# A change to a kernel

A Trainium2 kernel in Tile for eight cores. Each change is traced through the code before it is run; then its result is given, and at the end why.

## The inputs

From the reference program:

~~~python
kernel_name = 'mk_recurrent_d1_jaxref_r8_307a46'
~~~

The reference program's inputs, by name, type and shape, before any split over the cores:

~~~text
L0_attn_x: bfloat16 [2, 2048, 128]
L0_attn_cpe1_w: bfloat16 [128, 1, 3]
L0_attn_cpe1_b: bfloat16 [128]
L0_attn_norm1_g: bfloat16 [128]
L0_attn_norm1_b: bfloat16 [128]
L0_attn_in_w: bfloat16 [128, 128]
L0_attn_in_b: bfloat16 [128]
L0_attn_actp_w: bfloat16 [128, 128]
L0_attn_actp_b: bfloat16 [128]
L0_attn_dwc_w: bfloat16 [128, 1, 3]
L0_attn_dwc_b: bfloat16 [128]
L0_attn_qk_w: bfloat16 [128, 256]
L0_attn_qk_b: bfloat16 [256]
L0_attn_lepe_w: bfloat16 [128, 1, 3]
L0_attn_lepe_b: bfloat16 [128]
L0_attn_out_w: bfloat16 [128, 128]
L0_attn_out_b: bfloat16 [128]
L0_attn_cpe2_w: bfloat16 [128, 1, 3]
L0_attn_cpe2_b: bfloat16 [128]
L0_attn_norm2_g: bfloat16 [128]
L0_attn_norm2_b: bfloat16 [128]
L0_attn_fc1_w: bfloat16 [128, 512]
L0_attn_fc1_b: bfloat16 [512]
L0_attn_fc2_w: bfloat16 [512, 128]
L0_attn_fc2_b: bfloat16 [128]
L0_ffn_Wg: bfloat16 [8, 128]
L0_ffn_W1: bfloat16 [8, 256, 128]
L0_ffn_W2: bfloat16 [8, 256, 128]
L0_ffn_W3: bfloat16 [8, 128, 256]
~~~

## The kernel

This version passes the check below. Lines that stand in the diff are not repeated here, as marked.

~~~python
import contextlib
import numpy as np
import ml_dtypes
import concourse.bass as bass
import concourse.tile as tile
from concourse import mybir
from concourse.libnrt import PhysicalAddress, get_dma_mask_from_physical, logical_to_physical_core_id
BF = mybir.dt.bfloat16
F32 = mybir.dt.float32
ACTF = mybir.ActivationFunctionType
OP = mybir.AluOpType
NB = ml_dtypes.bfloat16
C_ID, C_CEN, C_HM, C_HM2, C_F9, C_E9, C_J = 0, 128, 256, 384, 528, 537, 546
KC = 548
def input_shard_spec():
    return {}
def _const_table():
    t = np.zeros((128, KC), np.float32)
    p = np.arange(128)
    t[:, C_ID:C_ID + 128] = np.eye(128)
    t[:, C_CEN:C_CEN + 128] = np.eye(128) - 1.0 / 128
    same = (p[:, None] // 8) == (p[None, :] // 8)
    t[:, C_HM:C_HM + 128] = same
    t[:, C_HM2:C_HM2 + 128] = same / 2048.0
    t[:, C_HM2 + 128:C_HM2 + 144] = (p[:, None] // 8 == np.arange(16)[None, :]) / 2048.0
    t[p, C_F9 + p % 8] = 1.0
    t[:, C_E9 + 8] = 1.0
    t[:, C_J] = 1.0 / 128
    return t.astype(NB)
def _ptab():
    t = np.zeros((8, 72, 664), np.float32)
    for me in range(8):
        for r in range(8):
            if r // 4 != me // 4:
                continue
            for i in range(8):
                t[me, r * 9 + i, i:128:8] = 1.0
            t[me, r * 9 + 8, 128:144] = 1.0
        for b in (0, 3):
            t[me, b, 144:664] = 1.0
            t[me, b + 1, 144 + 4] = 1.0 if me % 4 == 0 else 0.0
            t[me, b + 2, 144 + 515] = 1.0 if me % 4 == 3 else 0.0
    return t.astype(NB)
def _edge():
    t = np.zeros((8, 128, 5), np.float32)
    for me in range(8):
        ml = 0.0 if me % 4 == 0 else 1.0
        mr = 0.0 if me % 4 == 3 else 1.0
# ... lines 49 to 55 stand in the diff
    return t
def kernel(tc, ins, outs):
    nc = tc.nc
    A = lambda k: ins["L0_attn_" + k]
    x_in = A("x")[:, :, :].rearrange("b n c -> (b n) c")
    od = outs[0][:, :, :].rearrange("b n c -> (b n) c")
    ctab = nc.inline_tensor(_const_table(), name="ctab")
    ptab = nc.inline_tensor(_ptab(), name="ptab")
    btab = nc.inline_tensor(_edge(), name="btab")
    wscr = nc.dram_tensor("wscr", [8, 512], BF)
# ... lines 66 to 87 stand in the diff
        wdB = T("wdB", [128, 128, 3])
        inw = T("inw", [128, 128])
        actw = T("actw", [128, 128])
        qkw = T("qkw", [128, 256])
        wg = T("wg", [8, 128])
        w1o = T("w1o", [128, 2, 128])
        w2o = T("w2o", [128, 2, 128])
        w3o = T("w3o", [128, 256])
# ... lines 96 to 107 stand in the diff
            eng.dma_start(out=dst[i:i + 1, :], in_=A(k)[:, :, :].rearrange("c o k -> o (c k)"))
# ... lines 109 to 122 stand in the diff
        Y.dma_start(out=w3o[:], in_=ins["L0_ffn_W3"][bass.ds(pid, 1), :, :].rearrange("o d h -> (o d) h"))
        Y.dma_start(out=pt72[:], in_=ptab[bass.ds(pid, 1), :, :].rearrange("o p k -> (o p) k"))
        V.memset(qk2[:], 1.0)
        ones2 = T("ones2", [2, 264])
        V.memset(ones2[:], 1.0)
# ... lines 128 to 136 stand in the diff
        lw(G, "cpe1_w", wrowA, 0)
        lr(G, "cpe1_b")
# ... lines 139 to 166 stand in the diff
        V.scalar_tensor_tensor(out=nmr[:], in0=mv[:, 0:4, 0], scalar=-1.0, in1=rs0[:, 0:4], op0=OP.mult, op1=OP.mult)
        xnt = T("xnt", [128, 2, 2, 128])
        def xnt_v(cj):
            V.tensor_scalar(out=xnt[:, cj // 2, cj % 2, :], in0=xa[:, cj // 2, cj % 2, :], scalar1=mv[:, cj, 0:1], scalar2=rs0[:, cj:cj + 1], op0=OP.subtract, op1=OP.mult)
        def xnt_s(cj):
            S.activation(out=xnt[:, cj // 2, cj % 2, :], in_=xa[:, cj // 2, cj % 2, :], func=ACTF.Identity, bias=nmr[:, cj:cj + 1], scale=rs0[:, cj:cj + 1])
        xnt_s(2)
# ... lines 174 to 419 stand in the diff
        G.tensor_scalar(out=actg[:], in0=actw[:], scalar1=colA("norm1_g"), scalar2=1.0, op0=OP.mult, op1=OP.mult)
        for k in range(3):
# ... lines 422 to 441 stand in the diff
            eng.tensor_tensor(out=xws[e][:], in0=xo, in1=wB[:, e, :], op=OP.mult)
        ggs = {}
        def pf_mm(i):
            e, j = i // 2, i % 2
            gv = ggs.pop(i)[:].rearrange("q (c p j) -> q c j p", c=2, j=2)
            for cj in range(4):
                P.matmul(pf[:, cj, :], lhsT=gv[:, cj // 2, cj % 2, :], rhs=wall[:, e, 512 + j * 128:640 + j * 128],
                         start=(i == 0 and cj == 0), stop=(i == 15), skip_group_check=True)
        def step(i):
            e, j = i // 2, i % 2
            p1 = PX()
            P.matmul(p1[:], lhsT=wall[:, e, j * 128:(j + 1) * 128], rhs=xo, start=True, stop=True)
            s1 = wk.tile([128, 512], BF, name="s1")
            S.activation(out=s1[:], in_=p1[:], func=ACTF.Silu)
            p2 = PX()
            P.matmul(p2[:], lhsT=wall[:, e, 256 + j * 128:384 + j * 128], rhs=xws[e][:], start=True, stop=True)
            gg = wk.tile([128, 512], BF, name="gg")
            V.tensor_tensor(out=gg[:], in0=s1[:], in1=p2[:], op=OP.mult)
            ggs[i] = gg
            if i > 0:
                pf_mm(i - 1)
        kvb = T("kvb", [128, 144])
        a3 = T("a3", [128, 520])
        x2 = T("x2", [128, 520])
        qz = T("qz", [128, 520])
# ... lines 467 to 478 stand in the diff
            V.tensor_scalar(out=dn[:], in0=pd[:, 0:16 * m], scalar1=1e-6, scalar2=None, op0=OP.add)
            rz = T(f"rz{ci}", [128, m * 16])
            with nc.allow_low_precision("scale"):
                V.reciprocal(out=rz[:], in_=dn[:])
            rze = T(f"rze{ci}", [128, m, 16, 8])
            V.tensor_copy(out=rze[:].rearrange("p m h d -> p (m h) d"), in_=rz[:].unsqueeze(2).broadcast_to([128, m * 16, 8]))
# ... lines 485 to 491 stand in the diff
                o += 128 - a
# ... lines 493 to 506 stand in the diff
            S.activation(out=x2[:, c0:c0 + n], in_=p2[:, 0:n], func=ACTF.Identity, bias=bb[:, 11:12])
# ... lines 508 to 582 stand in the diff
            psos[c] = pso
            for j in range(2):
                o = pso[:, j * 128:(j + 1) * 128]
                for k in range(3):
                    b0 = 3 + 256 * c + k
                    P.matmul(o, lhsT=x2[:, b0:b0 + 256].rearrange("q (p j) -> q j p", j=2)[:, j, :], rhs=D2[k][:], start=(j == 0 and k == 0), stop=False, skip_group_check=True)
                P.matmul(o, lhsT=ones2[:, 0:128], rhs=fin2[:], start=False, stop=False, skip_group_check=True)
        def s_post(c):
# ... lines 591 to 608 stand in the diff
                        in_=ob[:, 256 * c:256 * c + 256].rearrange("p (j d) -> p j d", j=2))
            for arm in tc.SwitchCoreId([mybir.EngineType.Pool, mybir.EngineType.SP], n=128):
                r = arm.logical % 8
                base = arm.logical - r
                phys = [logical_to_physical_core_id(base + i, arm.node_id_4) for i in range(8)]
                if r:
                    to = PhysicalAddress.from_phys(phys[0], node_id=arm.node_id_4)
                    cc.remote_dma(every[:, r - 1, c, :], ob[:, 256 * c:256 * c + 256], remote_sem=cc.sems[2 + c],
                                  pid=to.pnc, routing_id=to.rid,
                                  dma_engine_mask=get_dma_mask_from_physical(phys[r], phys[0]))
                else:
                    inc = sum(bin(get_dma_mask_from_physical(phys[i], phys[0])).count("1") for i in range(1, 8))
                    cc.wait_inc(cc.sems[2 + c], inc, acquire=[every[:, :, c, :]])
                    Y.dma_start(out=od[512:4096, :].rearrange("(r c p j) d -> c p r (j d)", c=2, j=2, r=7)[c], in_=every[:, :, c, :])
~~~

## The check

Each version is built for the chip and then run in the instruction-level simulator with its race detector on. The run must end, and the outputs must be finite and agree with the reference within bounds. A version can fail by a data race, a semaphore race, a deadlock, NaN or inf, wrong values, a read of memory that it has not written, or a refusal by the build. The simulator fills memory that was never written with NaN and refuses most reads of bytes that still belong to an earlier tile. Tile gives a tile its slot at its first write; tiles of one tag take their slots in the order in which the code first writes them, while other ready work may be reordered; a deadlock over slots is found when the kernel is built. The race detector takes semaphore waits and drains, with what follows from them, as order. Queue order serves between TensorE's matmuls and transposes, except in the row-tile case below; on another engine it does not order a compute instruction's write after an earlier compute instruction's read, whatever the distance. It also counts as data races, when nothing orders them, two engines on one PSUM bank and 32-partition quadrant, reads included; two matmuls from different row tiles of one tiling mode into one bank and quadrant; and two Pool instructions in which different Q7 cores both read or both write the same 16 partitions, the cores being counted from each operand's start partition. A wait on an engine's compute instruction covers its earlier compute instructions. Most reads of SBUF or PSUM bytes last written under another tensor's name are refused, padding included.

## Change 1, to the kernel above

~~~diff
--- before.py
+++ after.py
@@ -49,7 +49,7 @@
         t[me, :, 0] = ml
         t[me, :, 1] = mr
         t[me, 0:4, 2] = ml
-        t[me, 4:8, 2] = mr
+        t[me, 32:36, 2] = mr
         t[me, :, 3:5] = 1.0
         t[me, 0:3, 3] = ml
         t[me, 125:128, 4] = mr
@@ -66,22 +66,25 @@
     with contextlib.ExitStack() as ctx:
         sb = ctx.enter_context(tc.sbuf_pool(name="sb", bufs=1))
         wk = ctx.enter_context(tc.sbuf_pool(name="wk", bufs=4))
-        ps = ctx.enter_context(tc.psum_pool(name="ps", bufs=4))
+        psw = ctx.enter_context(tc.psum_pool(name="psw", bufs=2))
+        psl = ctx.enter_context(tc.psum_pool(name="psl", bufs=2))
         pex = ctx.enter_context(tc.psum_pool(name="pex", bufs=3))
         pacc = ctx.enter_context(tc.psum_pool(name="pacc", bufs=1))
         T = lambda name, shape, dt=BF: sb.tile(shape, dt, name=name)
         V, S, P, G, Y = nc.vector, nc.scalar, nc.tensor, nc.gpsimd, nc.sync
-        def PS(n=512, dt=F32, parts=128):
-            return ps.tile([parts, n], dt, name="pst", tag="w", padded_shape=[128, 512 if dt == F32 else 1024])
-        def PX(n=512, dt=F32):
-            return pex.tile([128, n], dt, name="pxt", tag="e", padded_shape=[128, 512 if dt == F32 else 1024])
+        def ring(pool, tag):
+            def alloc(dt=F32):
+                n = 512 if dt == F32 else 1024
+                return pool.tile([128, n], dt, name="ps_" + tag, tag=tag)
+            return alloc
+        PW, PL, PX = ring(psw, "w"), ring(psl, "l"), ring(pex, "e")
         wall = T("wall", [128, 8, 768])
         all72 = T("all72", [72, 128])
         every = T("every", [128, 7, 2, 256])
         ctx.enter_context(tc.manual_schedule())
         cc = ctx.enter_context(tc.collective(replica_groups=[list(range(8))], shared_outs=[wall[:], all72[:], every[:]], sems=4))
         xa = T("xa", [128, 2, 2, 128])
-        xh = T("xh", [8, 128])
+        xh = T("xh", [36, 128])
         edge = T("edge", [128, 5], F32)
         pt72 = T("pt72", [72, 664])
         con = T("con", [128, KC])
@@ -96,12 +99,13 @@
         outw = T("outw", [128, 128])
         f1w = T("f1w", [128, 512])
         f2w = T("f2w", [128, 4, 128])
+        fc1r = T("fc1r", [1, 512])
         wrowA = T("wrowA", [2, 384])
         wrowB = T("wrowB", [2, 384])
         NA = ["cpe1_b", "norm1_g", "norm1_b", "in_b", "dwc_b"]
         NBR = ["actp_b", "lepe_b", "out_b", "cpe2_b", "norm2_g", "norm2_b"]
         rowsA = T("rowsA", [5, 128])
-        rowsB = T("rowsB", [10, 128])
+        rowsB = T("rowsB", [6, 128])
         qk2 = T("qk2", [2, 256])
         fin2 = T("fin2", [2, 128])
         def lw(eng, k, dst, i):
@@ -109,14 +113,17 @@
         def lr(eng, k):
             t, i = (rowsA, NA.index(k)) if k in NA else (rowsB, NBR.index(k))
             eng.dma_start(out=t[i:i + 1, :], in_=A(k)[None, :])
+        zz = T("zz", [128, 512])
+        V.memset(xh[:], 0.0)
+        V.memset(zz[:], 0.0)
+        pid = Y.partition_id()
+        Y.dma_start(out=xa[:], in_=x_in[bass.ds(pid * 512, 512), :].rearrange("(c p j) d -> p c j d", c=2, j=2))
         S.dma_start(out=con[:], in_=ctab[:, :])
         S.dma_start(out=inw[:], in_=A("in_w")[:, :])
         S.dma_start(out=wdB[:].rearrange("p c k -> p (c k)"), in_=A("dwc_w")[:, :, :].rearrange("c o k -> (o) (c k)").broadcast_to([128, 384]))
         S.dma_start(out=wg[:], in_=ins["L0_ffn_Wg"][:, :])
-        pid = Y.partition_id()
-        Y.dma_start(out=xa[:], in_=x_in[bass.ds(pid * 512, 512), :].rearrange("(c p j) d -> p c j d", c=2, j=2))
         Y.dma_start(out=xh[0:4, :], in_=x_in[bass.ds((pid * 512 + 4092) % 4096, 4), :])
-        Y.dma_start(out=xh[4:8, :], in_=x_in[bass.ds((pid * 512 + 512) % 4096, 4), :])
+        Y.dma_start(out=xh[32:36, :], in_=x_in[bass.ds((pid * 512 + 512) % 4096, 4), :])
         Y.dma_start(out=edge[:], in_=btab[bass.ds(pid, 1), :, :].rearrange("o p k -> (o p) k"))
         Y.dma_start(out=w1o[:], in_=ins["L0_ffn_W1"][bass.ds(pid, 1), :, :].rearrange("o (p j) d -> p (o j) d", j=2))
         Y.dma_start(out=w2o[:], in_=ins["L0_ffn_W2"][bass.ds(pid, 1), :, :].rearrange("o (p j) d -> p (o j) d", j=2))
@@ -128,9 +135,9 @@
         Y.dma_start(out=qkw[:], in_=A("qk_w")[:, :])
         Y.dma_start(out=qk2[0:1, :], in_=A("qk_b")[None, :])
         Y.dma_start(out=actw[:], in_=A("actp_w")[:, :])
-        Y.dma_start(out=rowsB[6:10, :], in_=A("fc1_b")[:].rearrange("(a b) -> a b", a=4))
         Y.dma_start(out=outw[:], in_=A("out_w")[:, :])
         Y.dma_start(out=f1w[:], in_=A("fc1_w")[:, :])
+        Y.dma_start(out=fc1r[:], in_=A("fc1_b")[None, :])
         Y.dma_start(out=f2w[:], in_=A("fc2_w")[:, :].rearrange("(k p) d -> p k d", p=128))
         Y.dma_start(out=fin2[0:1, :], in_=A("cpe2_b")[None, :])
         Y.dma_start(out=fin2[1:2, :], in_=A("fc2_b")[None, :])
@@ -139,28 +146,49 @@
         lw(G, "dwc_w", wrowA, 1)
         for n in ("norm1_g", "norm1_b", "in_b", "dwc_b"):
             lr(G, n)
+        lw(G, "lepe_w", wrowB, 0)
+        lw(G, "cpe2_w", wrowB, 1)
+        for n in ("actp_b", "lepe_b", "out_b", "cpe2_b", "norm2_g", "norm2_b"):
+            lr(G, n)
         ident = con[:, C_ID:C_ID + 128]
         cen = con[:, C_CEN:C_CEN + 128]
         half = T("half", [128, 8], F32)
         V.memset(half[:], -0.5)
         epsb = T("epsb", [128, 1], F32)
         V.memset(epsb[:], 1e-5)
-        m1 = T("m1", [128, 2], F32)
+        m1 = T("m1", [128, 1], F32)
         V.memset(m1[:], -1.0)
         mv = T("mv", [128, 5, 2], F32)
         V.memset(mv[:, 4, :], 1.0)
         warm = T("warm", [128, 1], F32)
         S.activation(out=warm[:], in_=epsb[:], func=ACTF.Sqrt)
+        pf = pacc.tile([128, 4, 128], F32, name="pf")
+        pfl = pf[:].rearrange("p a b -> p (a b)")
+        def keep(k, n=512):
+            for _ in range(k):
+                P.matmul(pfl[:, 0:n], lhsT=zz[:, 0:128], rhs=zz[:, 0:n], start=True, stop=True, skip_group_check=True)
+        keep(8)
         st = T("st", [128, 4, 6], F32)
-        sth = T("sth", [8, 6], F32)
+        sth = T("sth", [36, 6], F32)
         for cj in range(4):
             V.bn_stats(out=st[:, cj, :], in_=xa[:, cj // 2, cj % 2, :])
         for cj in range(4):
             V.bn_aggr(out=mv[:, cj, :], in_=st[:, cj, :])
         V.bn_stats(out=sth[:], in_=xh[:])
-        V.bn_aggr(out=mv[0:8, 4, :], in_=sth[:])
+        V.bn_aggr(out=mv[0:36, 4, :], in_=sth[:])
         sd = T("sd", [128, 5], F32)
         S.activation(out=sd[:], in_=mv[:, :, 1], func=ACTF.Sqrt, bias=epsb[:])
+        pxr = PX(BF)
+        for cj in range(4):
+            P.transpose(pxr[:, cj * 128:(cj + 1) * 128], xa[:, cj // 2, cj % 2, :], ident)
+        pr = PW(BF)
+        P.transpose(pr[:, 128:136], wg[:], ident[0:8, 0:8])
+        for k in range(3):
+            P.transpose(pr[:, 2 * k:2 * k + 2], wrowA[:].rearrange("w (c k) -> w k c", k=3)[:, k, :], ident[0:2, 0:2])
+        cwA = T("cwA", [128, 3, 2], F32)
+        V.tensor_copy(out=cwA[:].rearrange("p a b -> p (a b)"), in_=pr[:, 0:6])
+        wgT = T("wgT", [128, 8])
+        V.tensor_copy(out=wgT[:], in_=pr[:, 128:136])
         rs0 = T("rs0", [128, 5], F32)
         V.reciprocal(out=rs0[:], in_=sd[:])
         nmr = T("nmr", [128, 4], F32)
@@ -174,246 +202,237 @@
         xnt_s(3)
         xnt_v(0)
         xnt_v(1)
-        V.tensor_tensor(out=rs0[0:8, 4:5], in0=rs0[0:8, 4:5], in1=edge[0:8, 2:3], op=OP.mult)
-        xnh = T("xnh", [8, 128])
-        V.tensor_scalar(out=xnh[:], in0=xh[:], scalar1=mv[0:8, 4, 0:1], scalar2=rs0[0:8, 4:5], op0=OP.subtract, op1=OP.mult)
-        pr = PS(1024, BF)
-        for k in range(3):
-            P.transpose(pr[:, 2 * k:2 * k + 2], wrowA[:].rearrange("w (c k) -> w k c", k=3)[:, k, :], ident[0:2, 0:2])
+        V.tensor_tensor(out=rs0[0:36, 4:5], in0=rs0[0:36, 4:5], in1=edge[0:36, 2:3], op=OP.mult)
+        V.tensor_scalar(out=cwA[:, 1, 0:1], in0=cwA[:, 1, 0:1], scalar1=1.0, scalar2=None, op0=OP.add)
+        xnh = T("xnh", [36, 128])
+        V.tensor_scalar(out=xnh[:], in0=xh[:], scalar1=mv[0:36, 4, 0:1], scalar2=rs0[0:36, 4:5], op0=OP.subtract, op1=OP.mult)
         xr = T("xr", [128, 4, 128])
-        pxr = PX(1024, BF)
-        for cj in range(4):
-            P.transpose(pxr[:, cj * 128:(cj + 1) * 128], xa[:, cj // 2, cj % 2, :], ident)
-        cwA = T("cwA", [128, 3, 2], F32)
-        V.tensor_copy(out=cwA[:].rearrange("p a b -> p (a b)"), in_=pr[:, 0:6])
-        V.tensor_scalar(out=cwA[:, 1, 0:1], in0=cwA[:, 1, 0:1], scalar1=1.0, scalar2=None, op0=OP.add)
-        D1c, D1, DL, D2c, D2 = ([T(f"{n}{k}", [128, 128]) for k in range(3)] for n in ("D1c", "D1", "DL", "D2c", "D2"))
-        for k in range(3):
-            V.tensor_scalar(out=D1c[k][:], in0=cen, scalar1=cwA[:, k, 0:1], scalar2=None, op0=OP.mult)
+        S.copy(out=xr[:].rearrange("p a b -> p (a b)"), in_=pxr[:, 0:512])
+        wmine = T("wmine", [128, 768])
+        pwt = PX(BF)
+        w3v = w3o[:].rearrange("d (p j) -> d j p", j=2)
+        for j in range(2):
+            P.transpose(pwt[:, j * 128:(j + 1) * 128], w1o[:, j, :], ident)
+        for j in range(2):
+            P.transpose(pwt[:, 256 + j * 128:384 + j * 128], w2o[:, j, :], ident)
+        prA = PW(BF)
+        P.transpose(prA[:, 0:5], rowsA[:], ident[0:5, 0:5])
         xn = T("xn", [128, 520])
-        xnv = xn[:, 4:516].rearrange("q (c p j) -> q c j p", c=2, j=2)
-        pt = PS(1024, BF)
-        for cj in range(4):
+        pt = PL(BF)
+        for cj in (0, 2, 1, 3):
             P.transpose(pt[:, cj * 128:(cj + 1) * 128], xnt[:, cj // 2, cj % 2, :], ident)
-        P.transpose(pt[:, 512:520], xnh[:], ident[0:8, 0:8])
-        S.copy(out=xnv[:, 0], in_=pt[:, 0:256].rearrange("q (j p) -> q j p", j=2))
-        V.tensor_copy(out=xnv[:, 1], in_=pt[:, 256:512].rearrange("q (j p) -> q j p", j=2))
-        V.tensor_copy(out=xn[:, 0:4], in_=pt[:, 512:516])
-        V.tensor_copy(out=xn[:, 516:520], in_=pt[:, 516:520])
-        prA = PS(1024, BF)
-        P.transpose(prA[:, 0:5], rowsA[:], ident[0:5, 0:5])
+        P.transpose(pt[:, 512:516], xnh[0:4, :], ident[0:4, 0:4])
+        P.transpose(pt[:, 516:520], xnh[32:36, :], ident[32:36, 32:36])
         c16A = T("c16A", [128, 5])
         cA = T("cA", [128, 5], F32)
         V.tensor_copy(out=c16A[:], in_=prA[:, 0:5])
         V.tensor_copy(out=cA[:], in_=prA[:, 0:5])
         colA = lambda n: cA[:, NA.index(n):NA.index(n) + 1]
-        pb = PS()
+        D1c, D1, DL, D2c, D2 = ([T(f"{n}{k}", [128, 128]) for k in range(3)] for n in ("D1c", "D1", "DL", "D2c", "D2"))
+        for k in range(3):
+            V.tensor_scalar(out=D1c[k][:], in0=cen, scalar1=cwA[:, k, 0:1], scalar2=None, op0=OP.mult)
+        for c, cp in ((0, S.copy), (1, V.tensor_copy)):
+            cp(out=xn[:, 4 + 256 * c:260 + 256 * c].rearrange("q (p j) -> q j p", j=2), in_=pt[:, 256 * c:256 * c + 256].rearrange("q (j p) -> q j p", j=2))
+        S.copy(out=xn[:, 0:4], in_=pt[:, 512:516])
+        V.tensor_copy(out=xn[:, 516:520], in_=pt[:, 516:520])
+        pb = PW()
         P.matmul(pb[:, 0:1], lhsT=cen, rhs=c16A[:, 0:1], start=True, stop=True)
         P.matmul(pb[:, 1:2], lhsT=inw[:], rhs=c16A[:, 2:3], start=True, stop=True)
+        P.matmul(pb[:, 8:16], lhsT=cen, rhs=wgT[:], start=True, stop=True)
+        for j in range(2):
+            P.transpose(pwt[:, 512 + j * 128:640 + j * 128], w3v[:, j, :], ident)
         bb = T("bb", [128, 16], F32)
+        wgc = T("wgc", [128, 16])
         V.tensor_copy(out=bb[:, 0:1], in_=pb[:, 0:1])
+        V.tensor_tensor(out=bb[:, 1:2], in0=pb[:, 1:2], in1=colA("in_b"), op=OP.add)
+        V.tensor_copy(out=wgc[:, 0:8], in_=pb[:, 8:16])
+        V.tensor_tensor(out=wgc[:, 8:16], in0=pb[:, 8:16], in1=wgc[:, 0:8], op=OP.subtract)
         ch1 = [(1, 262), (263, 256)]
         ycs = T("ycs", [128, 520])
         sq = T("sq", [128, 520])
+        S.copy(out=wmine[:], in_=pwt[:, 0:768])
+        cc.remote_dma_broadcast_einops(wall[:], wmine[:], remote_sem=cc.sems[0], repeat="R p f -> S p R f")
+        cc.wait_inc(cc.sems[0], 16, acquire=[wall[:]])
         py1 = []
         for c0, n in ch1:
-            py = PS()
+            py = PL()
             py1.append(py)
             for k in range(3):
                 P.matmul(py[:, 0:n], lhsT=D1c[k][:], rhs=xn[:, c0 - 1 + k:c0 - 1 + k + n], start=(k == 0), stop=(k == 2))
             S.activation(out=sq[:, c0:c0 + n], in_=py[:, 0:n], func=ACTF.Square, bias=bb[:, 0:1])
-        S.activation(out=ycs[:, 1:263], in_=py1[0][:, 0:262], func=ACTF.Identity, bias=bb[:, 0:1])
-        V.tensor_scalar(out=ycs[:, 263:519], in0=py1[1][:, 0:256], scalar1=bb[:, 0:1], scalar2=None, op0=OP.add)
-        wmine = T("wmine", [128, 768])
-        pwt = PX(1024, BF)
-        for j in range(2):
-            P.transpose(pwt[:, j * 128:(j + 1) * 128], w1o[:, j, :], ident)
-        for j in range(2):
-            P.transpose(pwt[:, 256 + j * 128:384 + j * 128], w2o[:, j, :], ident)
-        w3v = w3o[:].rearrange("d (p j) -> d j p", j=2)
-        for j in range(2):
-            P.transpose(pwt[:, 512 + j * 128:640 + j * 128], w3v[:, j, :], ident)
-        V.tensor_copy(out=wmine[:], in_=pwt[:, 0:768])
-        cc.remote_dma_broadcast_einops(wall[:], wmine[:], remote_sem=cc.sems[0], repeat="R p f -> S p R f")
-        cc.wait_inc(cc.sems[0], 16, acquire=[wall[:]])
-        lr(G, "actp_b")
-        lw(G, "lepe_w", wrowB, 0)
-        lw(G, "cpe2_w", wrowB, 1)
-        for n in ("lepe_b", "out_b", "cpe2_b", "norm2_g", "norm2_b"):
-            lr(G, n)
+        pg = PX()
+        for cj in range(4):
+            P.matmul(pg[:, cj * 16:cj * 16 + 16], lhsT=xr[:, cj, :], rhs=wgc[:], start=True, stop=True)
+        ghalf = T("ghalf", [128, 1], F32)
+        V.tensor_scalar(out=ghalf[:], in0=colA("norm1_g"), scalar1=0.5, scalar2=None, op0=OP.mult)
+        wsum = T("wsum", [128, 1], F32)
+        V.reduce_sum(out=wsum[:], in_=cwA[:, :, 1], axis=mybir.AxisListType.X)
+        inwk = [T(f"inwk{k}", [128, 128]) for k in range(3)]
+        for k in range(3):
+            V.scalar_tensor_tensor(out=inwk[k][:], in0=inw[:], scalar=ghalf[:], in1=wdB[:, :, k], op0=OP.mult, op1=OP.mult)
+        b3 = T("b3", [128, 3], F32)
+        b3h = T("b3h", [128, 3], F32)
+        hl = T("hl", [128, 6])
+        G.tensor_scalar(out=b3[:, 0:1], in0=bb[:, 1:2], scalar1=wsum[:], scalar2=colA("dwc_b"), op0=OP.mult, op1=OP.add)
+        G.tensor_scalar(out=b3[:, 1:3], in0=cwA[:, 0:3:2, 1], scalar1=bb[:, 1:2], scalar2=-1.0, op0=OP.mult, op1=OP.mult)
+        G.tensor_scalar(out=b3h[:], in0=b3[:], scalar1=0.5, scalar2=1.0, op0=OP.mult, op1=OP.mult)
+        G.tensor_copy(out=hl[:, 0:3], in_=b3h[:])
+        G.tensor_tensor(out=hl[:, 3:6], in0=b3h[:], in1=hl[:, 0:3], op=OP.subtract)
         xn1 = T("xn1", [128, 520])
         xi = T("xi", [128, 520])
         act = T("act", [128, 520])
         def var_cols(sqt, pc):
-            pv = PS()
+            pv = PW()
             for i, (c, a) in enumerate(pc):
                 P.matmul(pv[:, i:i + 1], lhsT=sqt[:, c:c + 128], rhs=con[:, C_J:C_J + 1], start=True, stop=True)
             return pv
         def spread(rr, pc):
-            pB = PS()
+            pB = PW()
             o = 0
             for i, (c, a) in enumerate(pc):
                 P.matmul(pB[:, o:o + 128 - a], lhsT=rr[:, i:i + 1].broadcast_to([128, 128]), rhs=ident[:, a:128], start=True, stop=True)
                 o += 128 - a
             return pB, o
         pcs = [[(1, 0), (129, 0), (135, 122)], [(263, 0), (391, 0)]]
-        pvs, sds = [], []
-        for ci in range(2):
-            pvs.append(var_cols(sq, pcs[ci]))
-            sdt = T(f"sd1{ci}", [128, 3], F32)
-            sds.append(sdt)
-            S.activation(out=sdt[:, 0:len(pcs[ci])], in_=pvs[ci][:, 0:len(pcs[ci])], func=ACTF.Sqrt, bias=epsb[:])
-        ghalf = T("ghalf", [128, 1], F32)
-        V.tensor_scalar(out=ghalf[:], in0=colA("norm1_g"), scalar1=0.5, scalar2=None, op0=OP.mult)
-        inwk = [T(f"inwk{k}", [128, 128]) for k in range(3)]
-        for k in range(3):
-            V.scalar_tensor_tensor(out=inwk[k][:], in0=inw[:], scalar=ghalf[:], in1=wdB[:, :, k], op0=OP.mult, op1=OP.mult)
-        def ln1_tail(ci):
+        sds = [T(f"sd1{ci}", [128, 3], F32) for ci in range(2)]
+        rrs = [T(f"rr1{ci}", [128, 3]) for ci in range(2)]
+        def ln1_sd(ci):
+            pv = var_cols(sq, pcs[ci])
+            S.activation(out=sds[ci][:, 0:len(pcs[ci])], in_=pv[:, 0:len(pcs[ci])], func=ACTF.Sqrt, bias=epsb[:])
+        def ln1_rr(ci):
             m = len(pcs[ci])
-            rr = T(f"rr1{ci}", [128, 3])
             with nc.allow_low_precision("scale"):
-                V.reciprocal(out=rr[:, 0:m], in_=sds[ci][:, 0:m])
-            V.tensor_tensor(out=rr[:, ci:ci + 1], in0=rr[:, ci:ci + 1], in1=edge[:, 3 + ci:4 + ci], op=OP.mult)
-            pB, o = spread(rr, pcs[ci])
+                V.reciprocal(out=rrs[ci][:, 0:m], in_=sds[ci][:, 0:m])
+            V.tensor_tensor(out=rrs[ci][:, ci:ci + 1], in0=rrs[ci][:, ci:ci + 1], in1=edge[:, 3 + ci:4 + ci], op=OP.mult)
+        def ln1_mul(ci):
+            pB, o = spread(rrs[ci], pcs[ci])
             c = pcs[ci][0][0]
             V.tensor_tensor(out=xn1[:, c:c + o], in0=ycs[:, c:c + o], in1=pB[:, 0:o], op=OP.mult)
-        ln1_tail(0)
-        b3 = T("b3", [128, 3], F32)
-        wsum = T("wsum", [128, 1], F32)
-        V.tensor_tensor(out=bb[:, 1:2], in0=pb[:, 1:2], in1=colA("in_b"), op=OP.add)
-        V.reduce_sum(out=wsum[:], in_=cwA[:, :, 1], axis=mybir.AxisListType.X)
-        V.scalar_tensor_tensor(out=b3[:, 1:3], in0=cwA[:, 0:3:2, 1], scalar=bb[:, 1:2], in1=m1[:], op0=OP.mult, op1=OP.mult)
-        V.scalar_tensor_tensor(out=b3[:, 0:1], in0=bb[:, 1:2], scalar=wsum[:], in1=colA("dwc_b"), op0=OP.mult, op1=OP.add)
-        hl = T("hl", [128, 6])
-        V.tensor_scalar(out=hl[:, 0:3], in0=b3[:], scalar1=0.5, scalar2=None, op0=OP.mult)
-        V.scalar_tensor_tensor(out=hl[:, 3:6], in0=b3[:], scalar=0.5, in1=hl[:, 0:3], op0=OP.mult, op1=OP.subtract)
-        pr6 = PS(1024, BF)
+        ln1_sd(0)
+        S.activation(out=ycs[:, 1:263], in_=py1[0][:, 0:262], func=ACTF.Identity, bias=bb[:, 0:1])
+        V.tensor_scalar(out=ycs[:, 263:519], in0=py1[1][:, 0:256], scalar1=bb[:, 0:1], scalar2=None, op0=OP.add)
+        ln1_sd(1)
+        ln1_rr(0)
+        lg2 = T("lg2", [128, 4, 16], F32)
+        lg = T("lg", [128, 4, 8], F32)
+        srt = T("srt", [128, 4, 8], F32)
+        s12 = T("s12", [128, 4], F32)
+        dl = T("dl", [128, 4, 8], F32)
+        msk = T("msk", [128, 4, 8], F32)
+        th = T("th", [128, 4, 8], F32)
+        wtok = T("wtok", [128, 4, 8])
+        V.tensor_copy(out=lg2[:].rearrange("p a b -> p (a b)"), in_=pg[:, 0:64])
+        ln1_mul(0)
+        ln1_rr(1)
+        V.tensor_tensor(out=lg[:], in0=lg2[:, :, 0:8], in1=lg2[:, :, 8:16], op=OP.add)
+        pr6 = PW(BF)
         P.transpose(pr6[0:6, 0:128], hl[:], ident)
         xib = T("xib", [6, 128])
         V.tensor_copy(out=xib[:], in_=pr6[0:6, 0:128])
-        ln1_tail(1)
-        wgT = T("wgT", [128, 8])
-        prg = PS(1024, BF)
-        P.transpose(prg[:, 0:8], wg[:], ident[0:8, 0:8])
-        S.copy(out=wgT[:], in_=prg[:, 0:8])
-        S.copy(out=xr[:].rearrange("p a b -> p (a b)"), in_=pxr[:, 0:512])
         xiv = xi[:, 4:516].rearrange("q (c p j) -> q c j p", c=2, j=2)
         kt = T("kt", [128, 4, 128])
         vt = T("vt", [128, 4, 128])
         chx = [(2, 260), (262, 256)]
         pxs = []
+        thx = []
         def xi_mm(ci):
             c0, n = chx[ci]
-            px = PS()
+            px = PL()
             for k in range(3):
                 P.matmul(px[:, 0:n], lhsT=inwk[k][:], rhs=xn1[:, c0 - 1 + k:c0 - 1 + k + n], start=(k == 0), stop=False)
             P.matmul(px[:, 0:n], lhsT=xib[:], rhs=pt72[0:6, 144 + c0:144 + c0 + n], start=False, stop=True)
             pxs.append(px)
-        def xi_act(ci):
+            t = wk.tile([128, 264], BF, name="thx")
+            thx.append(t)
+            S.activation(out=t[:, 0:n], in_=px[:, 0:n], func=ACTF.Tanh)
+        def xi_mul(ci):
             c0, n = chx[ci]
-            th = wk.tile([128, 264], BF, name="thx")
-            S.activation(out=th[:, 0:n], in_=pxs[ci][:, 0:n], func=ACTF.Tanh)
-            V.scalar_tensor_tensor(out=xi[:, c0:c0 + n], in0=th[:, 0:n], scalar=1.0, in1=pxs[ci][:, 0:n], op0=OP.add, op1=OP.mult)
+            V.scalar_tensor_tensor(out=xi[:, c0:c0 + n], in0=thx[ci][:, 0:n], scalar=1.0, in1=pxs[ci][:, 0:n], op0=OP.add, op1=OP.mult)
             c = 2 if ci == 0 else 516
             G.tensor_scalar(out=xi[:, c:c + 2], in0=xi[:, c:c + 2], scalar1=edge[:, ci:ci + 1], scalar2=1.0, op0=OP.mult, op1=OP.mult)
         xi_mm(0)
-        xi_act(0)
-        pbg = PS()
-        P.matmul(pbg[:, 0:8], lhsT=cen, rhs=wgT[:], start=True, stop=True)
-        wgc = T("wgc", [128, 16])
-        V.tensor_copy(out=wgc[:, 0:8], in_=pbg[:, 0:8])
-        V.tensor_tensor(out=wgc[:, 8:16], in0=pbg[:, 0:8], in1=wgc[:, 0:8], op=OP.subtract)
+        ln1_mul(1)
+        V.tensor_tensor(out=lg[:], in0=lg[:], in1=rs0[:, 0:4].unsqueeze(2).broadcast_to([128, 4, 8]), op=OP.mult)
+        for cj in range(4):
+            V.max(out=srt[:, cj, :], in_=lg[:, cj, :])
+        xi_mul(0)
+        V.tensor_tensor(out=s12[:], in0=srt[:, :, 0], in1=srt[:, :, 1], op=OP.add)
+        V.tensor_tensor(out=msk[:], in0=lg[:], in1=srt[:, :, 1:2].broadcast_to([128, 4, 8]), op=OP.is_ge)
+        V.scalar_tensor_tensor(out=dl[:], in0=s12[:].unsqueeze(2).broadcast_to([128, 4, 8]), scalar=-0.5, in1=lg[:], op0=OP.mult, op1=OP.add)
         xi_mm(1)
-        xi_act(1)
+        S.activation(out=th[:], in_=dl[:], func=ACTF.Tanh)
+        xi_mul(1)
+        V.scalar_tensor_tensor(out=wtok[:], in0=th[:], scalar=1.0, in1=msk[:], op0=OP.add, op1=OP.mult)
         pks = []
         ek = T("ek", [128, 512])
         ktf = kt[:].rearrange("p a b -> p (a b)")
         vtf = vt[:].rearrange("p a b -> p (a b)")
         def k_mm(c):
-            pk = PS()
+            pk = PX()
             for j in range(2):
                 o = j * 128
                 P.matmul(pk[:, o:o + 128], lhsT=xiv[:, c, j, :], rhs=qkw[:, 128:256], start=True, stop=False)
                 P.matmul(pk[:, o:o + 128], lhsT=ones2[:, 0:128], rhs=qk2[:, 128:256], start=False, stop=True)
             pks.append(pk)
-            S.activation(out=ek[:, 256 * c:256 * c + 256], in_=pk[:, 0:256], func=ACTF.Exp, bias=m1[:, 0:1])
+            S.activation(out=ek[:, 256 * c:256 * c + 256], in_=pk[:, 0:256], func=ACTF.Exp, bias=m1[:])
         def k_out(c):
             V.scalar_tensor_tensor(out=ktf[:, 256 * c:256 * c + 256], in0=ek[:, 256 * c:256 * c + 256], scalar=1.0, in1=pks[c][:, 0:256], op0=OP.min, op1=OP.max)
-        pvt = PX(1024, BF)
+        pvt = PX(BF)
         def v_tr(c):
             for j in range(2):
                 P.transpose(pvt[:, (2 * c + j) * 128:(2 * c + j + 1) * 128], xiv[:, c, j, :], ident)
         k_mm(0)
+        k_mm(1)
         v_tr(0)
-        k_out(0)
-        k_mm(1)
         v_tr(1)
-        V.tensor_copy(out=vtf[:], in_=pvt[:, 0:512])
-        pg = PX()
-        for cj in range(4):
-            P.matmul(pg[:, cj * 16:cj * 16 + 16], lhsT=xr[:, cj, :], rhs=wgc[:], start=True, stop=True)
-        pkv = PS()
-        pc9 = PX()
-        for cj in range(4):
-            if cj == 2:
-                k_out(1)
-            P.matmul(pkv[:, 0:128], lhsT=vt[:, cj, :], rhs=kt[:, cj, :], start=(cj == 0), stop=(cj == 3))
-        for cj in range(4):
-            P.matmul(pc9[0:9, 0:128], lhsT=con[:, C_E9:C_E9 + 9], rhs=kt[:, cj, :], start=(cj == 0), stop=False)
-        kvm = T("kvm", [128, 128])
-        V.tensor_tensor(out=kvm[:], in0=pkv[:, 0:128], in1=con[:, C_HM:C_HM + 128], op=OP.mult)
-        P.matmul(pc9[0:9, 0:128], lhsT=con[:, C_F9:C_F9 + 9], rhs=kvm[:], start=False, stop=True)
-        mine9 = T("mine9", [9, 128])
-        V.tensor_copy(out=mine9[:], in_=pc9[0:9, 0:128])
-        cc.remote_dma_broadcast_einops(all72[:], mine9[:], remote_sem=cc.sems[1], repeat="R p f -> S (R p) f")
-        cc.wait_inc(cc.sems[1], 16, acquire=[all72[:]])
-        lg2 = T("lg2", [128, 4, 16], F32)
-        V.tensor_copy(out=lg2[:].rearrange("p a b -> p (a b)"), in_=pg[:, 0:64])
-        lg = T("lg", [128, 4, 8], F32)
-        V.tensor_tensor(out=lg[:], in0=lg2[:, :, 0:8], in1=lg2[:, :, 8:16], op=OP.add)
-        V.tensor_tensor(out=lg[:], in0=lg[:], in1=rs0[:, 0:4].unsqueeze(2).broadcast_to([128, 4, 8]), op=OP.mult)
-        srt = T("srt", [128, 4, 8], F32)
-        for cj in range(4):
-            V.max(out=srt[:, cj, :], in_=lg[:, cj, :])
-        s12 = T("s12", [128, 4], F32)
-        V.tensor_tensor(out=s12[:], in0=srt[:, :, 0], in1=srt[:, :, 1], op=OP.add)
-        dl = T("dl", [128, 4, 8], F32)
-        V.scalar_tensor_tensor(out=dl[:], in0=s12[:].unsqueeze(2).broadcast_to([128, 4, 8]), scalar=-0.5, in1=lg[:], op0=OP.mult, op1=OP.add)
-        msk = T("msk", [128, 4, 8], F32)
-        V.tensor_tensor(out=msk[:], in0=lg[:], in1=srt[:, :, 1:2].broadcast_to([128, 4, 8]), op=OP.is_ge)
-        th = T("th", [128, 4, 8], F32)
-        S.activation(out=th[:], in_=dl[:], func=ACTF.Tanh)
-        wtok = T("wtok", [128, 4, 8])
-        V.scalar_tensor_tensor(out=wtok[:], in0=th[:], scalar=1.0, in1=msk[:], op0=OP.add, op1=OP.mult)
-        pw = PS(1024, BF)
+        pw = PW(BF)
         for cj in range(4):
             P.transpose(pw[0:8, cj * 128:(cj + 1) * 128], wtok[:, cj, :], ident)
         wT = T("wT", [8, 512])
         S.activation(out=wT[:].rearrange("e (c p j) -> e c j p", c=2, j=2), in_=pw[0:8, 0:512].rearrange("e (c j p) -> e c j p", c=2, j=2), func=ACTF.Copy, scale=0.25)
         Y.dma_start(out=wscr[:, :], in_=wT[:])
         wB = T("wB", [128, 8, 512])
-        for h in range(2):
-            Y.dma_start(out=wB[:, 4 * h:4 * h + 4, :].rearrange("p e t -> p (e t)"), in_=wscr[4 * h:4 * h + 4, :].rearrange("e (o t) -> o (e t)", o=1).broadcast_to([128, 2048]))
+        for h in range(4):
+            Y.dma_start(out=wB[:, 2 * h:2 * h + 2, :].rearrange("p e t -> p (e t)"), in_=wscr[2 * h:2 * h + 2, :].rearrange("e (o t) -> o (e t)", o=1).broadcast_to([128, 1024]))
+        k_out(0)
+        V.tensor_copy(out=vtf[:], in_=pvt[:, 0:512])
+        k_out(1)
+        pkv = PX()
+        pc9 = PX()
+        for cj in range(4):
+            P.matmul(pkv[:, 0:128], lhsT=vt[:, cj, :], rhs=kt[:, cj, :], start=(cj == 0), stop=(cj == 3))
+        for cj in range(4):
+            P.matmul(pc9[0:9, 0:128], lhsT=con[:, C_E9:C_E9 + 9], rhs=kt[:, cj, :], start=(cj == 0), stop=False)
+        kvm = T("kvm", [128, 128])
+        V.tensor_tensor(out=kvm[:], in0=pkv[:, 0:128], in1=con[:, C_HM:C_HM + 128], op=OP.mult)
+        P.matmul(pc9[0:9, 0:128], lhsT=con[:, C_F9:C_F9 + 9], rhs=kvm[:], start=False, stop=True)
         ch3 = [(3, 258), (261, 256)]
         q = T("q", [128, 520])
-        pqs = []
-        for c0, n in ch3:
-            pq = PS()
+        def q_mm(ci):
+            c0, n = ch3[ci]
+            pq = PL()
             P.matmul(pq[:, 0:n], lhsT=qkw[:, 0:128], rhs=xi[:, c0:c0 + n], start=True, stop=False)
             P.matmul(pq[:, 0:n], lhsT=qk2[:, 0:128], rhs=ones2[:, 0:n], start=False, stop=True)
             eq = wk.tile([128, 264], BF, name="eq")
-            S.activation(out=eq[:, 0:n], in_=pq[:, 0:n], func=ACTF.Exp, bias=m1[:, 0:1])
-            V.scalar_tensor_tensor(out=q[:, c0:c0 + n], in0=eq[:, 0:n], scalar=1.0, in1=pq[:, 0:n], op0=OP.min, op1=OP.max)
-        prB = PS(1024, BF)
+            S.activation(out=eq[:, 0:n], in_=pq[:, 0:n], func=ACTF.Exp, bias=m1[:])
+            return lambda: V.scalar_tensor_tensor(out=q[:, c0:c0 + n], in0=eq[:, 0:n], scalar=1.0, in1=pq[:, 0:n], op0=OP.min, op1=OP.max)
+        q0, q1 = q_mm(0), q_mm(1)
+        mine9 = T("mine9", [9, 128])
+        V.tensor_copy(out=mine9[:], in_=pc9[0:9, 0:128])
+        cc.remote_dma_broadcast_einops(all72[:], mine9[:], remote_sem=cc.sems[1], repeat="R p f -> S (R p) f")
+        cc.wait_inc(cc.sems[1], 16, acquire=[all72[:]])
+        q0()
+        q1()
+        prB = PW(BF)
         for k in range(3):
             P.transpose(prB[:, 2 * k:2 * k + 2], wrowB[:].rearrange("w (c k) -> w k c", k=3)[:, k, :], ident[0:2, 0:2])
-        P.transpose(prB[:, 16:26], rowsB[:], ident[0:10, 0:10])
+        P.transpose(prB[:, 16:22], rowsB[:], ident[0:6, 0:6])
         cwB = T("cwB", [128, 3, 2], F32)
         V.tensor_copy(out=cwB[:].rearrange("p a b -> p (a b)"), in_=prB[:, 0:6])
-        cB = T("cB", [128, 10], F32)
-        V.tensor_copy(out=cB[:], in_=prB[:, 16:26])
-        c16B = T("c16B", [128, 10])
-        V.tensor_copy(out=c16B[:], in_=prB[:, 16:26])
+        cB = T("cB", [128, 6], F32)
+        V.tensor_copy(out=cB[:], in_=prB[:, 16:22])
+        c16B = T("c16B", [128, 6])
+        V.tensor_copy(out=c16B[:], in_=prB[:, 16:22])
         colB = lambda n: cB[:, NBR.index(n):NBR.index(n) + 1]
         V.tensor_scalar(out=cwB[:, 1, 1:2], in0=cwB[:, 1, 1:2], scalar1=1.0, scalar2=None, op0=OP.add)
         actg = T("actg", [128, 128])
@@ -422,20 +441,26 @@
             G.tensor_scalar(out=DL[k][:], in0=ident, scalar1=cwB[:, k, 0:1], scalar2=1.0, op0=OP.mult, op1=OP.mult)
         for k in range(3):
             G.tensor_scalar(out=D1[k][:], in0=ident, scalar1=cwA[:, k, 0:1], scalar2=1.0, op0=OP.mult, op1=OP.mult)
-        pb2 = PS()
+        pb2 = PW()
         P.matmul(pb2[:, 0:1], lhsT=actw[:], rhs=c16A[:, 2:3], start=True, stop=True)
         P.matmul(pb2[:, 1:2], lhsT=cen, rhs=c16B[:, 3:4], start=True, stop=True)
-        for k in range(4):
-            P.matmul(pb2[:, 2 + k:3 + k], lhsT=f1w[:, k * 128:(k + 1) * 128], rhs=c16B[:, 5:6], start=True, stop=True)
         V.tensor_tensor(out=bb[:, 2:3], in0=pb2[:, 0:1], in1=colB("actp_b"), op=OP.add)
         V.tensor_copy(out=bb[:, 3:4], in_=pb2[:, 1:2])
-        V.tensor_tensor(out=bb[:, 4:8], in0=pb2[:, 2:6], in1=cB[:, 6:10], op=OP.add)
         V.tensor_tensor(out=bb[:, 11:12], in0=colA("cpe1_b"), in1=colB("out_b"), op=OP.add)
         for c0, n in ch3:
-            pa = PS()
+            pa = PX()
             P.matmul(pa[:, 0:n], lhsT=actg[:], rhs=xn1[:, c0:c0 + n], start=True, stop=True)
             S.activation(out=act[:, c0:c0 + n], in_=pa[:, 0:n], func=ACTF.Silu, bias=bb[:, 2:3])
-        pf = pacc.tile([128, 4, 128], F32, name="pf")
+        pls = []
+        for c0, n in ch3:
+            pl = PL()
+            pls.append(pl)
+            for k in range(3):
+                P.matmul(pl[:, 0:n], lhsT=DL[k][:], rhs=xi[:, c0 - 1 + k:c0 - 1 + k + n], start=(k == 0), stop=False)
+        pfb = PW()
+        P.matmul(pfb[0:1, 0:512], lhsT=c16B[:, 5:6], rhs=f1w[:], start=True, stop=True)
+        f1b = T("f1b", [1, 512])
+        V.tensor_tensor(out=f1b[:], in0=fc1r[:], in1=pfb[0:1, 0:512], op=OP.add)
         xo = xn[:, 4:516]
         xws = [T(f"xw{e}", [128, 512]) for e in range(8)]
         def xw(e, eng):
@@ -467,12 +492,12 @@
         xcs = T("xcs", [128, 512])
         sq2 = T("sq2", [128, 512])
         xn2 = T("xn2", [128, 512])
-        hT = T("hT", [128, 4, 512])
+        hT = T("hT", [128, 2, 2, 2, 256])
         pcd = [[(3, 0), (131, 0), (133, 126)], [(261, 0), (389, 0)]]
         rzes = []
         def den(ci):
             m = len(pcd[ci])
-            pd = PS()
+            pd = PW()
             for i, (c, a) in enumerate(pcd[ci]):
                 P.matmul(pd[:, 16 * i:16 * i + 16], lhsT=q[:, c:c + 128], rhs=kvb[:, 128:144], start=True, stop=True)
             dn = T(f"dn{ci}", [128, m * 16], F32)
@@ -485,7 +510,7 @@
             rzes.append(rze)
         def scale_q(ci):
             c0, n = ch3[ci]
-            pz = PS()
+            pz = PW()
             o = 0
             for i, (c, a) in enumerate(pcd[ci]):
                 P.matmul(pz[:, o:o + 128 - a], lhsT=rzes[ci][:, i, :, :].rearrange("p h d -> p (h d)"), rhs=ident[:, a:128], start=True, stop=True)
@@ -493,14 +518,12 @@
             V.tensor_tensor(out=qz[:, c0:c0 + n], in0=q[:, c0:c0 + n], in1=pz[:, 0:n], op=OP.mult)
         def lepe_attn(ci):
             c0, n = ch3[ci]
-            pl = PS()
-            for k in range(3):
-                P.matmul(pl[:, 0:n], lhsT=DL[k][:], rhs=xi[:, c0 - 1 + k:c0 - 1 + k + n], start=(k == 0), stop=False)
+            pl = pls[ci]
             P.matmul(pl[:, 0:n], lhsT=kvb[:, 0:128], rhs=qz[:, c0:c0 + n], start=False, stop=True)
             V.scalar_tensor_tensor(out=a3[:, c0:c0 + n], in0=pl[:, 0:n], scalar=colB("lepe_b"), in1=act[:, c0:c0 + n], op0=OP.add, op1=OP.mult)
         def out_proj(ci):
             c0, n = ch3[ci]
-            p2 = PS()
+            p2 = PL()
             for k in range(3):
                 P.matmul(p2[:, 0:n], lhsT=D1[k][:], rhs=xn[:, c0 - 1 + k:c0 - 1 + k + n], start=(k == 0), stop=False)
             P.matmul(p2[:, 0:n], lhsT=outw[:], rhs=a3[:, c0:c0 + n], start=False, stop=True)
@@ -508,75 +531,79 @@
             c = 3 if ci == 0 else 516
             G.tensor_scalar(out=x2[:, c:c + 1], in0=x2[:, c:c + 1], scalar1=edge[:, ci:ci + 1], scalar2=1.0, op0=OP.mult, op1=OP.mult)
         pv2 = {}
+        pys = {}
         def conv2(c):
-            py = PS()
+            py = PL()
+            pys[c] = py
             for k in range(3):
                 P.matmul(py[:, 0:256], lhsT=D2c[k][:], rhs=x2[:, 3 + 256 * c + k:3 + 256 * c + k + 256], start=(k == 0), stop=(k == 2))
             S.activation(out=sq2[:, 256 * c:256 * c + 256], in_=py[:, 0:256], func=ACTF.Square, bias=bb[:, 3:4])
             S.activation(out=xcs[:, 256 * c:256 * c + 256], in_=py[:, 0:256], func=ACTF.Identity, bias=bb[:, 3:4])
-            pv2[c] = var_cols(sq2, [(256 * c, 0), (256 * c + 128, 0)])
         rr2 = {}
         def ln2a(c):
+            pv = var_cols(sq2, [(256 * c, 0), (256 * c + 128, 0)])
             vv = T(f"vv{c}", [128, 2], F32)
-            V.tensor_scalar(out=vv[:], in0=pv2[c][:, 0:2], scalar1=1e-5, scalar2=None, op0=OP.add)
+            V.tensor_scalar(out=vv[:], in0=pv[:, 0:2], scalar1=1e-5, scalar2=None, op0=OP.add)
             rr2[c] = T(f"rr2{c}", [128, 2])
             G.tensor_tensor(out=rr2[c][:], in0=vv[:], in1=half[:, 0:2], op=OP.pow)
         def ln2b(c):
             pB, o = spread(rr2[c], [(256 * c, 0), (256 * c + 128, 0)])
             V.tensor_tensor(out=xn2[:, 256 * c:256 * c + 256], in0=xcs[:, 256 * c:256 * c + 256], in1=pB[:, 0:256], op=OP.mult)
         f1g = T("f1g", [128, 512])
-        for e in range(3):
-            xw(e, V)
-        xw(3, G)
         for k in range(3):
             G.tensor_scalar(out=D2c[k][:], in0=cen, scalar1=cwB[:, k, 1:2], scalar2=1.0, op0=OP.mult, op1=OP.mult)
+        xw(0, V)
+        xw(1, V)
+        for e in range(2, 8):
+            xw(e, G)
         step(0)
-        step(1)
-        step(2)
-        pe = PS()
+        pe = PW()
         P.matmul(pe[:, 0:144], lhsT=all72[:], rhs=pt72[:, 0:144], start=True, stop=True)
         V.tensor_tensor(out=kvb[:], in0=pe[:, 0:144], in1=con[:, C_HM2:C_HM2 + 144], op=OP.mult)
+        step(1)
+        den(0)
+        step(2)
+        den(1)
         step(3)
-        den(0)
+        scale_q(0)
+        scale_q(1)
         step(4)
-        den(1)
-        scale_q(0)
+        lepe_attn(0)
         step(5)
-        xw(4, G)
-        lepe_attn(0)
-        scale_q(1)
+        lepe_attn(1)
+        out_proj(0)
         step(6)
+        out_proj(1)
+        step(7)
+        conv2(0)
         G.tensor_scalar(out=f1g[:], in0=f1w[:], scalar1=colB("norm2_g"), scalar2=1.0, op0=OP.mult, op1=OP.mult)
-        out_proj(0)
-        lepe_attn(1)
-        step(7)
-        xw(5, V)
-        out_proj(1)
         step(8)
-        conv2(0)
-        step(9)
         conv2(1)
         ln2a(0)
+        step(9)
+        ln2a(1)
         step(10)
-        xw(6, V)
-        ln2a(1)
         ln2b(0)
         step(11)
-        xw(7, V)
         ln2b(1)
         for k in range(3):
             G.tensor_scalar(out=D2[k][:], in0=ident, scalar1=cwB[:, k, 1:2], scalar2=1.0, op0=OP.mult, op1=OP.mult)
         for i in range(12, 16):
             step(i)
-        def gelu(c):
-            for k in range(4):
-                ph = PS()
-                P.matmul(ph[:, 0:256], lhsT=f1g[:, k * 128:(k + 1) * 128], rhs=xn2[:, 256 * c:256 * c + 256], start=True, stop=True)
-                S.activation(out=hT[:, k, 256 * c:256 * c + 256], in_=ph[:, 0:256], func=ACTF.Gelu, bias=bb[:, 4 + k:5 + k])
+        phs = {}
+        def fc1(c, alloc):
+            for h in range(2):
+                ph = alloc()
+                phs[c, h] = ph
+                for i in range(2):
+                    k = 2 * h + i
+                    P.matmul(ph[:, 256 * i:256 * i + 256], lhsT=f1g[:, k * 128:(k + 1) * 128], rhs=xn2[:, 256 * c:256 * c + 256], start=True, stop=False)
+                    P.matmul(ph[:, 256 * i:256 * i + 256], lhsT=f1b[:, k * 128:(k + 1) * 128], rhs=ones2[0:1, 0:256], start=False, stop=True)
+        def gelu(c, h):
+            S.activation(out=hT[:, c, h, :, :].rearrange("p i t -> p (i t)"), in_=phs[c, h][:], func=ACTF.Gelu)
         gate = T("gate", [128, 512])
         tg = T("tg", [128, 512])
         ob = T("ob", [128, 512])
-        pfl = pf[:].rearrange("p a b -> p (a b)")
         psos = {}
         def s_pre(c):
             pso = PX()
@@ -591,18 +618,22 @@
             pso = psos[c]
             for k in range(4):
                 for j in range(2):
-                    P.matmul(pso[:, j * 128:(j + 1) * 128], lhsT=hT[:, k, 256 * c:256 * c + 256].rearrange("q (p j) -> q j p", j=2)[:, j, :], rhs=f2w[:, k, :],
+                    P.matmul(pso[:, j * 128:(j + 1) * 128], lhsT=hT[:, c, k // 2, k % 2, :].rearrange("q (p j) -> q j p", j=2)[:, j, :], rhs=f2w[:, k, :],
                              start=False, stop=(k == 3), skip_group_check=True)
             tmp = wk.tile([128, 256], BF, name="tmp")
             V.tensor_tensor(out=tmp[:], in0=gate[:, 256 * c:256 * c + 256], in1=pso[:, 0:256], op=OP.mult)
             V.tensor_tensor(out=ob[:, 256 * c:256 * c + 256], in0=tmp[:], in1=xa[:, c, :, :].rearrange("p j d -> p (j d)"), op=OP.add)
+        fc1(0, PW)
+        gelu(0, 0)
+        gelu(0, 1)
+        pf_mm(15)
+        fc1(1, PL)
         s_pre(0)
-        gelu(0)
-        pf_mm(15)
         s_pre(1)
         S.activation(out=tg[:], in_=pfl, func=ACTF.Tanh)
         V.scalar_tensor_tensor(out=gate[:], in0=tg[:], scalar=1.0, in1=pfl, op0=OP.add, op1=OP.mult)
-        gelu(1)
+        gelu(1, 0)
+        gelu(1, 1)
         for c in range(2):
             s_post(c)
             Y.dma_start(out=od[256 * c:256 * c + 256, :].rearrange("(p j) d -> p j d", j=2),
~~~

### Trace

1. The hunks, in the diff's order.
- `_edge`: the right-halo mask moves from rows 4:8 to rows 32:36.
- Pools: `ps` (4) becomes `psw` (2) and `psl` (2), with helpers `PW`, `PL`, `PX`. `xh` becomes `[36, 128]`.
- New `fc1r`; `rowsB` shrinks to 6 rows. `xh` and `zz` are memset, and the right halo is loaded to `xh[32:36]`.
- `rowsB` and `wrowB` loads move earlier. `m1` narrows to one column. `pf` is allocated early and `keep(8)` writes it. Halo statistics run over 36 partitions. `pxr` and `pr` move up.
- `pt` takes six transposes, the last two from `xnh[0:4]` and `xnh[32:36]`. Gate, LN1, b3, k/v, q and lepe are reordered across tags w, l, e.
- `fc1_b` is folded into `f1b` through a matmul; `hT` gets a new shape; the steps and the tail are reordered.

2. PSUM space: `psw` 2 + `psl` 2 + `pex` 3 + `pacc` 1 = 8 tiles. Each is 512 fp32 or 1024 bf16, so 2 KiB, one bank. Eight banks exist, so it fits exactly.

3. Halo rows: are rows 4..31 of `xh` written? `V.memset(xh[:], 0.0)` covers 36 rows, then the two DMAs overwrite 0:4 and 32:36 under the same name. For rows 4..31 the variance is 0 and `sd` = sqrt(1e-5), which is finite. `rs0[0:36, 4:5]` times `edge[0:36, 2:3]` reads a table whose unset rows are 0. `mv[:, 4, :]` is memset to 1.0 before `bn_aggr` writes rows 0:36. Values are finite, and every operand starts at partition 0.

4. Slots on tag e, three banks. The order is `pxr`, `pwt`, `pg`, `pk0`, `pk1`, `pvt`, `pkv`, `pc9`, `pa`, `pa`, then the `p1`/`p2` tiles and the two `pso` tiles. `pk0` takes the slot of `pxr`, whose last reader `S.copy(out=xr...)` stands earlier. `pk1` takes that of `pwt`, last read by the `wmine` copy, also earlier. `pvt` takes that of `pg`, read by the `lg2` copy before `k_mm(0)`. `pkv` needs `k_out(0)` and `pc9` needs the `vtf` copy out of `pvt`; both stand before it. No cycle appears.

5. Slots on tag l, two banks. The order is `pt`, `py0`, `py1`, `px0`, `px1`, `pq0`, `pq1`, `pl0`, `pl1`, `p2`, `p2`, the two `conv2` tiles and two `ph`. `py1` waits for the copies out of `pt`, which precede it. `px0` waits for the `ycs` activation, placed after `ln1_sd(0)` and before `xi_mm(0)`. `pl0` waits for `q0()`, issued earlier. `out_proj(0)` waits for `lepe_attn(0)`, issued before step(5). The order closes.

6. Slots on tag w, two banks: `pr`, `prA`, `pb`, `pv0`, `pv1`, `pB0`, `pr6`, `pB1`, `pw` and onward. `pb` needs the `cwA` and `wgT` copies, both earlier. `pv1` needs the reads of `pb` into `bb` and `wgc`, both earlier. `pr6` needs the `sd` read of `pv1`, which is in `ln1_sd(1)`. This tag closes too.

7. `pf`: does `keep` spoil the accumulator? It multiplies memset zeros with `start=True`. Later `pf_mm(0)` has `start=(i == 0 and cj == 0)`, whose first matmul clears the bank's bits, so the other column groups overwrite. The values are right, and all of these have K=128.

8. `ph` in `fc1`: two column groups share one bank, but group i=0 ends with its K=1 matmul before i=1 starts, so the clear hits a finished sum. `f1b` is written by VectorE at row 0 and read as `lhsT` from partition 0 with `ones2[0:1]`. These pairs mix K=128 and K=1, different tiling modes, all at row position 0.

9. Now the halo transposes:
`P.transpose(pt[:, 512:516], xnh[0:4, :], ident[0:4, 0:4])`
`P.transpose(pt[:, 516:520], xnh[32:36, :], ident[32:36, 32:36])`.
The question is whether both touch one bank from different row tiles. `pt` is bf16 `[128, 1024]`, one 2 KiB bank; columns 512..519 are bytes 1024..1039 of that bank. The stationary operand of each has 4 partitions and 128 columns, and the output covers 128 partitions, so all four quadrants. The Trainium skill's tensor-engine page states that the row part of a tile position follows from where the operands start in SBUF, at 0, 32, 64 or 96. The first is therefore row tile 0 and the second row tile 32. K is 4 for both and M is 128 for both, so the tiling mode is the same: 32 rows by 128 columns.

10. Does anything order them? They are adjacent on the TensorE queue, and no engine reads between them: the first reader is the copy of `pt` into `xn`, after both. Both inputs come from the same `xnh` instruction, so no wait falls between them. Queue order would serve inside one row tile, but the check excepts row tiles. The Trainium skill's PSUM page says that different row tiles may not access one PSUM bank at the same time and that software must synchronise them. The disjoint columns do not help, since the conflict goes by bank and quadrant. The old code had a single transpose of `xnh[:]` with `ident[0:8, 0:8]`, one row tile, so splitting it made the pair. Tile's tracking gives two TensorE instructions queue order only. This suspicion stays open as an unordered pair.

11. Could the earlier `pt` transposes separate them? Those four have K=128 and come before both, so they do not stand between. No other matmul does either, since `pb` comes later. The conflict holds on every core.

12. Remaining places, briefly. `prA` and `pr` use K = 2, 5 and 8, all at row 0, so they make no such pair. `pfb[0:1, 0:512]` is one bank, and `fc1r` is DMA-written before its VectorE read. The new GpSimd operations on `b3`, `b3h` and `hl` use SBUF only and all 128 partitions from 0, so each Q7 core stays on its own rows. `hl` is bf16, and `pr6` takes its transpose as bf16. `hT[:, c, k // 2, k % 2, :]` matches the layout that `gelu` writes, with 256 tokens per pair.

13. Weighing: slots, space, initialisation and operand starts close. The one fault is the pair of transposes from row tiles 0 and 32 into the same bank and quadrants, adjacent and with nothing to order them. It is met early, before the first convolution, on every schedule. The forecast is a data race reported on the bank of `pt`.

Verdict before the run: it fails with a data race (chance of passing: 6 in 100).

### Result

The version failed with a data race.

~~~text
concourse.bass_interp.WorkerRaceCondition: Worker process crashed during simulation: 1 (exit code 1), 2 (exit code 1), 3 (exit code 1), 4 (exit code 1), 5 (exit code 1), 6 (exit code 1), 7 (exit code 1), 8 (exit code 1)
Worker 1 raised bass_rust.PsumBankConflict: PSUM bank conflict (core 0): PE WRITE(ps_l_258) and the earlier PE WRITE(ps_l_258) both use PSUM bank 2, partitions 0-31, and nothing orders them: the earlier instruction is PE instruction #52 and engine PE is only synchronized with PE instructions through #32. PSUM collision: two Tensor Engine matmuls from different row tiles (stationary operands at SBUF partitions 0 and 32, tiling mode 32x128) write the same PSUM bank quadrant (partitions 0-127 and 0-127) without ordering. The PE array runs different row tiles of one tiling mode concurrently; on tr [cut]
Prior Instruction I-263 :  PE Matmult out=[dt.bfloat16@ps_l_258_set+512:[[1024, 128], [1, 4]]] in=[dt.bfloat16@con_124_set:[[548, 4], [1, 4]], dt.bfloat16@xnh_245_set:[[128, 4], [1, 128]]] start_tensor_calc=True stop_tensor_calc=True is_transpose=True tile_size=(32, 128) tile_position=(0, 0) ldweights=False  layer=timed_kernel
Current Instruction I-264 :  PE Matmult out=[dt.bfloat16@ps_l_258_set+516:[[1024, 128], [1, 4]]] in=[dt.bfloat16@con_124_set+17568:[[548, 4], [1, 4]], dt.bfloat16@xnh_245_set+4096:[[128, 4], [1, 128]]] start_tensor_calc=True stop_tensor_calc=True is_transpose=True tile_size=(32, 128) tile_position=(32, 0) ldweights=False  update:S[PE_88]+=6 layer=timed_kernel
Prior Instruction Traceback:
File "kernel.py", line 224, in kernel
P.transpose(pt[:, 512:516], xnh[0:4, :], ident[0:4, 0:4])
~~~

## Trying a fix

Steps 9 and 10 found it: instructions I-263 and I-264 are the halo transposes, from SBUF partitions 0 and 32 in mode 32x128, both writing bank 2 of `ps_l_258`. A repair must leave one row tile; a single 36-row transpose does so without another bank.

~~~diff
--- before.py
+++ after.py
@@ -222,6 +222,5 @@
         for cj in (0, 2, 1, 3):
             P.transpose(pt[:, cj * 128:(cj + 1) * 128], xnt[:, cj // 2, cj % 2, :], ident)
-        P.transpose(pt[:, 512:516], xnh[0:4, :], ident[0:4, 0:4])
-        P.transpose(pt[:, 516:520], xnh[32:36, :], ident[32:36, 32:36])
+        P.transpose(pt[:, 512:548], xnh[:], ident[0:36, 0:36])
         c16A = T("c16A", [128, 5])
         cA = T("cA", [128, 5], F32)
@@ -235,5 +234,5 @@
             cp(out=xn[:, 4 + 256 * c:260 + 256 * c].rearrange("q (p j) -> q j p", j=2), in_=pt[:, 256 * c:256 * c + 256].rearrange("q (j p) -> q j p", j=2))
         S.copy(out=xn[:, 0:4], in_=pt[:, 512:516])
-        V.tensor_copy(out=xn[:, 516:520], in_=pt[:, 516:520])
+        V.tensor_copy(out=xn[:, 516:520], in_=pt[:, 544:548])
         pb = PW()
         P.matmul(pb[:, 0:1], lhsT=cen, rhs=c16A[:, 0:1], start=True, stop=True)
~~~

One transpose starts at partition 0, so no second row tile writes the bank. Halo row 32 lands in column 512 + 32 = 544, where the patched copy reads. Rows 4 to 31 are finite zeros, because `xh` is zeroed and the mask is zero there. Columns 512 to 547 fit in the 1024 of the tile, and no slot is added. The remaining risk is a later fault in the large reordering that this early stop hid. Chance of passing: 84 in 100.

The patched version passed the check.

The run confirms that one 36-row transpose removes the race and that the copy from column 544 yields right values; the patched version was not run on a chip. It cures the fault, giving up only the two four-row transposes. "A repair must leave one row tile" is too strict: a separate bank for the second transpose would also serve. No other printed place needs mending.

## Why change 1 failed

The Trainium skill's PSUM page decides the case: different row tiles may not access one bank at the same time, and software must synchronise them, so queue order does not count. Before the change, one transpose of the whole halo tile meant one row tile. On a chip, the same page reports error 1004, or silently wrong sums at one or two columns; whether these two short transposes overlap there is not run.

The trace in hindsight. The forecast was right, and steps 9 to 11 decided it.

Step 5 holds on a recount of "`px0` waits for the `ycs` activation". Tag l has two banks and runs `pt`, `py0`, `py1`, `px0`; `py0` takes the free slot, `py1` that of `pt`, and `px0` follows that activation in any case, since its matmuls read `xn1`, which `ln1_mul(0)` makes from `ycs`.

Step 8 holds too: its K=128 and K=1 matmuls all sit at row position 0, so they are not a pair from different row tiles. Step 3's "every operand starts at partition 0" holds for the halo arithmetic; the right-halo DMA and the second transpose of step 9 start at partition 32.

The failing version reached the simulator, so its slot orders passed the build. The patched version leaves those orders as they were, and its run settles that the halo, `keep` and `fc1` values pass in the simulator.

To carry over. When two TensorE operations of one tiling mode take their operands from different row tiles, check that their outputs lie in different PSUM banks or 32-partition quadrants, or that a semaphore wait or an explicit drain orders them; disjoint columns and queue order do not separate row tiles. Splitting one small-K operation into two is one way to make such a pair.
